# A change to a kernel

A Trainium2 kernel in raw Bass. Each change is traced through the code before it is run; then its result is given, and at the end why.

## The inputs

From the reference program:

~~~python
kernel_name = 'mk_sandwich_d1_jaxref_r4_e9ebc0'
_drawn_inputs = setup_inputs
def setup_inputs(seed: int=0):
    np.random.seed(seed)
    _w = jnp.asarray
    def _L0_attn_setup():
        import jax, jax.numpy as jnp
        import numpy as np
        B, S, HIDDEN = (2, 512, 1024)
        TP = 2
        PART = HIDDEN // TP
        NUM_HEADS = 16 // TP
        HEAD_DIM = PART // NUM_HEADS
        MASKED_BIAS = -10000.0
        key = jax.random.key(seed)
        k_x, k_wq, k_bq, k_wo, k_bo = jax.random.split(key, 5)
        x = jax.random.normal(k_x, (B, S, HIDDEN), dtype=jnp.float32)
        w_qkv = jax.random.normal(k_wq, (3 * PART, HIDDEN), dtype=jnp.float32) * 0.02
        b_qkv = jax.random.normal(k_bq, (3 * PART,), dtype=jnp.float32) * 0.02
        w_o = jax.random.normal(k_wo, (HIDDEN, PART), dtype=jnp.float32) * 0.02
        b_o = jax.random.normal(k_bo, (HIDDEN,), dtype=jnp.float32) * 0.02
        return {'x': x, 'w_qkv': w_qkv, 'b_qkv': b_qkv, 'w_o': w_o, 'b_o': b_o}
    _L0_attn_in = _L0_attn_setup()
    def _L0_ffn_setup():
        import jax, jax.numpy as jnp
        import numpy as np
        RANKS = (8, 16, 32, 64)
        TOPK = 1
        SCALING = 1.0 / 4
        key = jax.random.key(seed)
        ks = jax.random.split(key, 7)
        D_IN, D_OUT, MAX_R, N_RANKS = (1024, 1024, 64, len(RANKS))
        B_, S_ = (4, 512)
        return {'hidden_states': jax.random.normal(ks[0], (B_, S_, D_IN), jnp.float32), 'W': jax.random.normal(ks[1], (D_OUT, D_IN), jnp.float32) * 0.02, 'b': jax.random.normal(ks[2], (D_OUT,), jnp.float32) * 0.02, 'A': jax.random.normal(ks[3], (MAX_R, D_IN), jnp.float32) * 0.02, 'B': jnp.zeros((D_OUT, MAX_R), jnp.float32) + jax.random.normal(ks[4], (D_OUT, MAX_R), jnp.float32) * 0.02, 'gate_w': jax.random.normal(ks[5], (N_RANKS, D_IN), jnp.float32) * 0.02, 'gate_b': jax.random.normal(ks[6], (N_RANKS,), jnp.float32) * 0.02}
    _L0_ffn_in = _L0_ffn_setup()
    _d = {'L0_attn_x': _L0_attn_in['x'], 'L0_attn_w_qkv': _L0_attn_in['w_qkv'], 'L0_attn_b_qkv': _L0_attn_in['b_qkv'], 'L0_attn_w_o': _L0_attn_in['w_o'], 'L0_attn_b_o': _L0_attn_in['b_o'], 'L0_ffn_W': _L0_ffn_in['W'], 'L0_ffn_b': _L0_ffn_in['b'], 'L0_ffn_A': _L0_ffn_in['A'], 'L0_ffn_B': _L0_ffn_in['B'], 'L0_ffn_gate_w': _L0_ffn_in['gate_w'], 'L0_ffn_gate_b': _L0_ffn_in['gate_b']}
    _x0 = _d['L0_attn_x']
    _d['L0_attn_x'] = jax.random.normal(jax.random.fold_in(jax.random.key(seed), 1), (8, 512, 1024), dtype=_x0.dtype)
    del _x0
    return _d
def setup_inputs(seed=0):
    import zlib
    import numpy as np
    out = dict(_drawn_inputs(seed))
    spreads = {}
    factors = {'L0_ffn_b': 3.238, 'L0_ffn_gate_b': 22.242}
    for name, (base, spread) in spreads.items():
        noise = np.random.default_rng([zlib.crc32(name.encode()), seed]).standard_normal(out[name].shape)
        drawn = base * np.exp(spread * noise) if base else spread * noise
        out[name] = jnp.asarray(drawn.astype(out[name].dtype))
    for name, factor in factors.items():
        out[name] = (out[name] * factor).astype(out[name].dtype)
    return out
~~~

## The kernel

This version passes the check below. Parts that the changes do not touch are left out, as marked.

~~~python
from collections import namedtuple
from contextlib import ExitStack
import concourse.bass as bass
from concourse import mybir
ALU = mybir.AluOpType
ACT = mybir.ActivationFunctionType
AX = mybir.AxisListType
F32 = mybir.dt.float32
F32R = mybir.dt.float32r
U32 = mybir.dt.uint32
# ... lines 11 to 17 stand in the diff
            return ctx.enter_context(nc.sbuf_tensor(name, shape, dt))
# ... lines 19 to 23 left out
class Output:
    AHEAD = 4
    def __init__(self, nc, ctx, whole, S, D, PART, R, NAG):
        def sb(name, shape, dt, c=ctx):
            return c.enter_context(nc.sbuf_tensor(name, shape, dt))
        def sem(name):
            return whole.enter_context(nc.semaphore(name))
        KD, KV = D // P, PART // P
        self.R, self.KV = R, KV
# ... lines 33 to 96 left out
def attention_phase(nc, whole, x, wqkvT, bqk, bv, valsT, wl_late, vals_stored, ps_o, C, W, woT, bo, wagT, BT, gb):
    NB, S, D = x.shape
    E = wqkvT.shape[1]
    PART = E // 3
    HD = 64
    NH = PART // HD
    NPAIR = NH // 2
    KD = D // P
    NT = S // P
    assert NT == 4 and NH == 8 and S == 512
    PT_OFF = [0, 512, 896, 1152]
    PT_N = 1280
# ... lines 109 to 115 stand in the diff
        ([("v", 2, 0, WHOLE)], [("v", 3, 0, WHOLE)]),
# ... lines 117 to 141 left out
    with ExitStack() as ctx:
        def sb(name, shape, dt, c=ctx):
            return c.enter_context(nc.sbuf_tensor(name, shape, dt))
        def sem(name):
            return whole.enter_context(nc.semaphore(name))
# ... lines 147 to 161 left out
        with ExitStack() as early:
# ... lines 163 to 168 stand in the diff
        masked = sb("masked", [P, 1], F32)
        cnt = sb("cnt", [P, 4], F32)
        bqk_s = sb("bqk_s", [P, 2 * NPAIR], F32)
        bv_s = sb("bv_s", [HD, NH], F32)
        stats = sb("stats", [P, NT, 12], F32)
        mv = sb("mv", [P, NT, 2], F32)
        var_eps = sb("var_eps", [P, NT], F32)
        rstd = sb("rstd", [P, NT], F32)
        nmean = sb("nmean", [P, NT], F32)
        shift0 = sb("shift0", [P, 1], F32)
        mone = sb("mone", [P, 1], F32)
        hold = sb("hold", [1, 15], F32)
        nm = sb("nm", [P, 2, 4], F32)
        acc = sb("acc", [P, 2, 4], F32)
        wm = sb("wm", [P, 2, 4], F32)
# ... lines 184 to 190 stand in the diff
        ps_v = ctx.enter_context(nc.psum_tensor("ps_v", [P, 512], F32))
        x_landed = [sem(f"x_landed{i}") for i in range(NT)]
# ... lines 193 to 202 left out
        xn_ready = sem("xn_ready")
# ... lines 204 to 210 stand in the diff
        x_full = sem("x_full")
# ... lines 212 to 223 left out
        q_low = sem("q_low")
# ... lines 225 to 230 stand in the diff
        mask_done = sem("mask_done")
        max_done = sem("max_done")
        nm_ready = sem("nm_ready")
        exp_done = sem("exp_done")
# ... lines 235 to 241 stand in the diff
        vlo_done = sem("vlo_done")
        vals_ready = sem("vals_ready")
# ... lines 244 to 261 stand in the diff
        W_CHUNKS = [[k] for k in range(KD)] + [[k, k + 1] for k in range(0, KD, 2)]
# ... lines 263 to 406 left out
        def gpsimd(pool):
            def layernorm(t, b):
                n, q = 4 * b + t, t
                pool.wait_ge(mv_ready, n + 1)
                pool.tensor_tensor(var_eps[:, q:q + 1], mv[:, q, 1:2], eps[:, :], ALU.add).then_inc(ve_done, 1)
# ... lines 412 to 414 left out
                pool.drain()
                if isinstance(b, int) and n == 0:
                    pool.tensor_tensor(shift0[:, :], nmean[:, q:q + 1], rstd[:, q:q + 1], ALU.mult).then_inc(x0_shift, 1)
                    return
                at = x_tile(t, b)
                pool.tensor_scalar(at, at, nmean[:, q:q + 1], rstd[:, q:q + 1], ALU.add, ALU.mult)\
                    .then_inc(xn_ready, 1)
            def denominator(h, b):
                H, q = 8 * b + h, h % 2
                pool.wait_ge(exp_done, H + 1)
                pool.tensor_tensor(cw[:, q, :], wm[:, q, :], cnt[:, :], ALU.mult).then_inc(cw_done, 1)
                pool.wait_ge(cw_done, H + 1)
                pool.tensor_tensor(den[:, q, :], cw[:, q, :], acc[:, q, :], ALU.add).then_inc(den_ready, 1)
# ... lines 428 to 446 stand in the diff
                    if g == 0 or t == 1:
                        pool.wait_ge(x_hi_act, 6 * b + 4 * g + t - 5)
                    else:
                        pool.wait_ge(q_full, 4 * b)
                        pool.wait_ge(x_raw, 8 * b - 6 + 2 * t)
                        pool.tensor_tensor(hold[:, 1 + t:2 + t], mone[0:1, :], mone[0:1, :], ALU.mult)
                        pool.tensor_scalar(x_place(xTh, t, g), x_turned(t, b, g), 1.0, 1.0, ALU.mult, ALU.mult)\
                            .then_inc(x_hi_pool, 1)
                        pool.wait_ge(x_hi_pool, 2 * b + t - 3)
                    pool.tensor_tensor(x_place(xTl, t, g), x_turned(t, b, g), x_place(xTh, t, g).bitcast(F32),
                                       ALU.subtract).then_inc(x_lo_pool, 1)
# ... lines 458 to 470 left out
            def next_low(n):
                _, _, raw_place, hi, lo = W.chunks[n]
                pool.wait_ge(next_hi, n + 1)
                pool.tensor_tensor(lo, raw_place, hi.bitcast(F32), ALU.subtract).then_inc(next_lo_pool, 1)
            def tile_scale(c, row, n):
                pool.wait_ge(W.mv_ready[c], n + 1)
                pool.tensor_tensor(W.var_eps[row], W.mv[row][:, 1:2], eps[:, :], ALU.add)
                pool.drain()
                pool.tensor_tensor(W.rstd[row], W.var_eps[row], mhalf[:, :], ALU.pow)
                pool.drain()
# ... lines 481 to 488 left out
            def last_body(b):
                turns = ((W.z_done, 2), (W.zf_done, 2), (W.out_done, 2), (W.x2_full, 2), (W.x1_done, 2),
                         (W.out_stored[0], 16), (W.out_stored[1], 16), (W.f_done, 3))
                for at, (done, turn) in enumerate(turns):
                    pool.memset(hold[:, 5 + at:6 + at], 0.0).then_inc(done, turn)
# ... lines 494 to 521 left out
            for i in range(NT):
                pool.memset(cnt[:, i:i + 1], float(S - (i + 1) * P)).then_inc(consts, 1)
# ... lines 524 to 530 stand in the diff
            pool.wait_ge(consts, 13)
# ... lines 532 to 535 left out
            for t in range(NT):
                layernorm(t, 0)
            pool.wait_ge(w_hi, 1)
            pool.tensor_tensor(wl_chunk(0), raw_chunk(0), wh_chunk(0).bitcast(F32), ALU.subtract).then_inc(w0_lo, 1)
# ... lines 540 to 542 left out
        def vector(dve):
            def layernorm_stats(t, b):
# ... lines 545 to 550 left out
                dve.drain()
                dve.bn_aggr(mv[:, q, :], stats[:, q, :]).then_inc(mv_ready, 1)
            def x0_low(t):
                for g in range(2):
                    dve.wait_ge(x0_hi, 2 * t + g + 1)
                    dve.tensor_tensor(x_place(xTl, t, g), x0_bank(t, g)[:, :].rearrange("p (k t) -> p k t", k=4),
                                      x_place(xTh, t, g).bitcast(F32), ALU.subtract).then_inc(x_lo_dve, 1)
# ... lines 558 to 560 left out
            def x_low(g, b):
                for t in ((2, 3) if g == 0 else (0,)):
                    dve.wait_ge(x_hi_act, 6 * b + 4 * g + t - 5)
                    dve.tensor_tensor(x_place(xTl, t, g), x_turned(t, b, g), x_place(xTh, t, g).bitcast(F32),
                                      ALU.subtract).then_inc(x_lo_dve, 1)
            def p_lo(h, g, b):
                n = PT_GROUP[g][1] // P
                dve.wait_ge(t_hi, 3 * (8 * b + h) + g + 1)
                dve.tensor_tensor(LOW_GROUPS[g].rearrange("p (n c) -> p n c", n=n),
                                  ps_t[g % 2][:, 0:n * P].rearrange("p (n c) -> p n c", n=n),
                                  HIGH_GROUPS[g].bitcast(F32), ALU.subtract).then_inc(t_lo, 1)
# ... lines 572 to 579 left out
            def k_lo(p, b):
                dve.wait_ge(k_high, 4 * b + p + 1)
                for s in range(2):
                    own = slice(0, HD) if s == 0 else slice(HD, P)
                    last = dve.scalar_tensor_tensor(
                        out=kst[p % 2][own, s, 1, :], in0=k_bank(p, b)[own, :],
                        scalar=bqk_s[own, NPAIR + p:NPAIR + p + 1],
# ... lines 587 to 595 stand in the diff
                dve.wait_ge(s_done, H + 1)
                dve.memset(hold[:, 0:1], 0.0).then_inc(held, 1)
                m = maskf[:, :].bitcast(U32)
                diag = ps_s[:, 384:1536].rearrange("p (i c) -> p i c", c=384)[:, :, 0:P]
                dve.copy_predicated(diag, m.unsqueeze(1).to_broadcast([P, 3, P]),
                                    masked[:, :].unsqueeze(1).to_broadcast([P, 3, P])).then_inc(mask_done, 1)
                dve.copy_predicated(ps_s[:, 896:1024], m, masked[:, :].to_broadcast([P, P])).then_inc(mask_done, 1)
# ... lines 603 to 609 left out
            def reciprocal(h, b):
                dve.wait_ge(den_ready, 8 * b + h + 1)
                dve.reciprocal(rden[:, h % 2, :], den[:, h % 2, :]).then_inc(rden_ready, 1)
            def vals_sum(h, b):
# ... lines 614 to 616 left out
                dve.scalar_tensor_tensor(out=vt[0:HD, :], in0=ps_v[0:HD, :], scalar=bv_s[:, h:h + 1],
                                         in1=vt[HD:P, :], op0=ALU.add, op1=ALU.add).then_inc(vals_ready, 1)
            def next_low(n):
                _, _, raw_place, hi, lo = W.chunks[n]
                dve.wait_ge(next_hi, n + 1)
                dve.tensor_tensor(lo, raw_place, hi.bitcast(F32), ALU.subtract).then_inc(next_lo, 1)
            def tile_vals_low(n):
                dve.wait_ge(W.v_hi, n + 1)
                dve.tensor_tensor(W.vl[:, n % 2, :, :], W.vraw[:, n % 2, :, :], W.vh[:, n % 2, :, :].bitcast(F32),
                                  ALU.subtract).then_inc(W.v_ready, 1)
            def tile_out(n, half, statistics=True):
# ... lines 628 to 631 left out
                dve.tensor_tensor(W.y[n][:, cols], ps_j[half][:, :], W.bo_s[:, cols], ALU.add).then_inc(W.y_done, 1)
                if not statistics:
                    return
                dve.drain()
                dve.bn_stats(W.stats[0][:, 6 * half:6 * half + 6], W.y[n][:, cols])
                if half == 1:
                    dve.drain()
                    dve.bn_aggr(W.mv[n], W.stats[0]).then_inc(W.mv_ready[0], 1)
            def tile_statistics(n):
# ... lines 641 to 643 left out
                dve.drain()
                dve.bn_aggr(W.mv[4], W.stats[1]).then_inc(W.mv_ready[1], 1)
            def product_statistics(n):
                for half in range(2):
                    dve.bn_stats(W.stats[0][:, 6 * half:6 * half + 6], W.y[n][:, PART * half:PART * half + PART])
                dve.drain()
                dve.bn_aggr(W.mv[n], W.stats[0]).then_inc(W.mv_ready[0], 1)
            def tile_low():
                for g in range(2):
                    dve.wait_ge(W.x2_hi, g + 1)
                    dve.tensor_tensor(W.x2Tl[0][:, 4 * g:4 * g + 4, :],
                                      ps_s[:, 512 * g:512 * g + 512].rearrange("p (k t) -> p k t", k=4),
                                      W.x2Th[0][:, 4 * g:4 * g + 4, :].bitcast(F32), ALU.subtract).then_inc(W.x2_lo, 1)
            def lows(h, part, b):
                for kind, p, row, ks in between(BETWEEN, h, part, b):
                    if ks is not FIRST:
                        {"q": q_lo, "k": k_lo, "v": v_lo}[kind](p, row)
            def body(b):
# ... lines 662 to 667 stand in the diff
                        x_low(0, b + 1)
# ... lines 669 to 692 left out
                    if h not in SOON:
# ... lines 694 to 699 stand in the diff
                        x_low(1, b + 1)
            def last_body(b):
# ... lines 702 to 707 left out
                p_lo(0, 0, b)
# ... lines 709 to 716 stand in the diff
                reciprocal(2, b)
# ... lines 718 to 799 left out
        def scalar(act):
# ... lines 801 to 810 left out
            def x_back(t, g, b):
                act.wait_ge(x_full, 8 * b - 7 + 2 * t + g)
                act.activation(x_half(t, b, g), x_bank(t, g)[:, :], ACT.Copy).then_inc(x_raw, 1)
            def x_high(g, b):
# ... lines 815 to 818 left out
                for t in range(4 if g == 0 else 2):
                    act.wait_ge(x_raw, 8 * b - 7 + 2 * t + g)
                    act.activation(x_place(xTh, t, g), x_turned(t, b, g), ACT.Copy).then_inc(x_hi_act, 1)
            def p_hi(h, g, b):
                n = PT_GROUP[g][1] // P
# ... lines 824 to 833 stand in the diff
                    own = slice(0, HD) if s == 0 else slice(HD, P)
# ... lines 835 to 837 left out
            def k_hi(p, b):
                act.wait_ge(k_full, 4 * b + p + 1)
                for s in range(2):
                    own = slice(0, HD) if s == 0 else slice(HD, P)
                    last = act.activation(kst[p % 2][own, s, 0, :], k_bank(p, b)[own, :], ACT.Identity,
                                          bias=bqk_s[own, NPAIR + p:NPAIR + p + 1])
# ... lines 844 to 849 stand in the diff
                H, q = 8 * b + h, h % 2
                act.wait_ge(nm_ready, H + 1)
                act.activation(wm[:, q, 0:3], nm[:, q, 0:3], ACT.Exp, bias=masked[:, :])
                for i in range(NT):
                    n = (i + 1) * P
                    last = act.activation(pr[:, q, S_OFF[i]:S_OFF[i] + n], ps_s[:, S_OFF[i]:S_OFF[i] + n], ACT.Exp,
                                          bias=nm[:, q, i:i + 1], accum_out=acc[:, q, i:i + 1])
# ... lines 857 to 863 stand in the diff
                what, _, raw_place, hi, _ = W.chunks[n]
                act.wait_ge(next_landed[n], 32 if what == "B" else 16)
                act.activation(hi, raw_place, ACT.Copy).then_inc(next_hi, 1)
            def tile_vals_high(n):
# ... lines 868 to 870 left out
                act.activation(W.vh[:, n % 2, :, :], W.vraw[:, n % 2, :, :], ACT.Copy).then_inc(W.v_hi, 1)
            def tile_norm(out_, in_, c, row, done, n=0):
# ... lines 873 to 875 left out
                for half in range(2):
                    cols = slice(PART * half, PART * half + PART)
                    act.activation(out_[:, cols], in_[:, cols], ACT.Identity, scale=W.rstd[row], bias=W.shift[row])\
                        .then_inc(done, 1)
# ... lines 880 to 885 left out
            def highs(h, part, b):
                for kind, p, row, ks in between(BETWEEN, h, part, b):
                    if ks is not FIRST:
                        {"q": q_hi, "k": k_hi, "v": v_hi}[kind](p, row)
            def backs(h, place, b):
                for t, g in turned(h, place):
# ... lines 892 to 899 stand in the diff
                        x_high(0, b + 1)
# ... lines 901 to 903 left out
                    if h < NH and h not in LATE_EXPS:
# ... lines 905 to 926 left out
# ... lines 927 to 932 stand in the diff
# ... lines 933 to 937 left out
# ... lines 938 to 945 stand in the diff
# ... lines 946 to 948 left out
# ... lines 949 to 955 stand in the diff
# ... lines 956 to 959 left out
# ... lines 960 to 966 stand in the diff
                p_hi(3, 1, b)
# ... lines 968 to 974 stand in the diff
# ... lines 975 to 977 left out
# ... lines 978 to 984 stand in the diff
                vals_lo_part(4, b)
                tile_vals_high(3)
# ... lines 987 to 993 stand in the diff
                p_hi(6, 0, b)
# ... lines 995 to 1001 stand in the diff
                p_hi(7, 0, b)
# ... lines 1003 to 1009 stand in the diff
                tile_vals_high(4)
            def split_w(n):
                act.wait_ge(w_landed[n % RAW], 16 * (n // RAW + 1))
                act.activation(wh_chunk(n), raw_chunk(n), ACT.Copy).then_inc(w_hi, 1)
# ... lines 1014 to 1029 left out
            with act.Fori(0, NB - 1) as b:
                body(b)
            last_body(NB - 1)
        def last_low(dve):
            _, _, raw_place, hi, lo = W.chunks[W.B]
            dve.wait_ge(next_hi, W.B + 1)
            dve.tensor_tensor(lo, raw_place, hi.bitcast(F32), ALU.subtract).then_inc(next_lo, 1)
# ... lines 1037 to 1066 stand in the diff
                if o <= at < o + n:
                    last = pe.transpose(ps_t[g % 2][:, at - o:at - o + P],
                                        pr[:, h % 2, S_OFF[i] + j * P:S_OFF[i] + (j + 1) * P], ident[:, :])
# ... lines 1070 to 1077 stand in the diff
            def transpose_x0(t):
# ... lines 1079 to 1089 left out
            def transpose_x(t, g, b):
                pe.wait_ge(xn_ready, 4 * b + t + 1)
                if (t, g) == (0, 0):
                    pe.wait_ge(v_low, 4 * b)
# ... lines 1094 to 1105 left out
            def bank_free(kind, p, b, last):
                if kind == "k":
                    if p == 3 and not last:
                        pe.wait_ge(x_raw, 8 * b + 4)
                    elif p == 2:
                        pe.wait_ge(v_low, 4 * b + 3)
# ... lines 1112 to 1121 left out
            def project(kind, p, b, ks, last=False):
                ps = (k_bank if kind == "k" else q_bank)(p, b)
                first = isinstance(b, int) and b == 0 and p < 2
# ... lines 1125 to 1127 left out
                if (kind, p) == ("k", 0) and not first:
# ... lines 1129 to 1132 left out
                    for w, xT in ((wh, xTh), (wl, xTh), (wh, xTl)):
# ... lines 1134 to 1136 left out
                        for k in ks:
                            done = pe.matmul(ps[:, :], w[:, k, c:c + P], xT[:, k, :],
                                             start=(k == 0 and w is wh and xT is xTh),
                                             stop=(k == KD - 1 and xT is xTl), skip_group_check=True)
                else:
                    for k in ks:
                        for w, xT in ((wh, xTh), (wh, xTl), (wl, xTh)):
                            done = pe.matmul(ps[:, :], w[:, k, c:c + P], xT[:, k, :],
                                             start=(k == 0 and w is wh and xT is xTh), stop=(k == KD - 1 and w is wl),
                                             skip_group_check=True)
# ... lines 1147 to 1150 left out
            def chunk(k, w, xT, first=0, last=S):
                for kind, ps in (("k", ps_j[0]), ("q", ps_j[1])):
                    c = (kind == "k") * PART
                    done = pe.matmul(ps[:, first:last], w[:, k, c:c + P], xT[:, k, first:last],
# ... lines 1155 to 1158 left out
            def project_v(t, b, ks):
# ... lines 1160 to 1168 left out
                for k in ks:
                    w_high = wh_v[:, k, :]
                    for xT, w in ((xTh, w_high), (xTh, wl_values(k)), (xTl, w_high)):
                        done = pe.matmul(ps_j[t % 2][:, :], xT[:, k, t * P:(t + 1) * P], w,
# ... lines 1173 to 1191 left out
            def tile_product(n, half, ks):
                if ks[0] == 0:
                    pe.wait_ge(W.v_ready, n + 1)
                    if n == 0:
                        pe.wait_ge(next_lo, W.KV - 1)
                        pe.wait_ge((k_low, q_low)[half], 4 * NB)
                    else:
                        pe.wait_ge(W.y_done, 2 * n - 1 + half)
                for k in ks:
                    if (n, half, k) == (0, 0, W.KV - 1):
                        pe.wait_ge(next_lo, W.KV)
                    for a, w in ((W.vh, W.woh), (W.vh, W.wol), (W.vl, W.woh)):
                        done = pe.matmul(ps_j[half][:, :], a[:, n % 2, k, :], w[:, k, PART * half:PART * half + PART],
                                         start=(k == 0 and a is W.vh and w is W.woh), stop=(k == W.KV - 1 and a is W.vl))
                if ks[-1] == W.KV - 1:
                    done.then_inc(W.o_full, 1)
            def transpose_tile():
                pe.wait_ge(exp_done, 8 * NB)
                for g in range(2):
                    pe.wait_ge(W.x2n_ready, g + 1)
                    for k in range(4):
                        done = pe.transpose(ps_s[:, 512 * g + k * P:512 * g + (k + 1) * P],
                                            W.x2n[:, (4 * g + k) * P:(4 * g + k + 1) * P], ident[:, :])
                    done.then_inc(W.x2_full, 1)
            def step(kind, p, row, ks, last):
                if kind == "v":
                    project_v(p, row, ks)
                else:
# ... lines 1220 to 1232 stand in the diff
            def body(b):
                for h in range(SLOTS):
                    if h < NH and h != BEHIND and h not in AHEAD:
                        scores(h, b)
                    steps(h, 0, b)
# ... lines 1238 to 1246 left out
                    steps(h, 1, b)
                    turns(h, 2, b)
                    if h + 1 in AHEAD:
                        scores(h + 1, b)
# ... lines 1251 to 1265 stand in the diff
                        transpose_p(pe, h - 1, 0, b)
                        transpose_p(pe, h - 1, 1, b)
                    if h < 4:
                        steps(h, 1, b, True)
                    else:
                        tile_product(h - 4, 0, whole)
                    if h + 1 < NH:
# ... lines 1273 to 1281 stand in the diff
                transpose_p(pe, NH - 1, 0, b)
                transpose_p(pe, NH - 1, 1, b)
                tile_product(3, 1, whole[3:])
            pe.wait_ge(consts, 15)
            for t in range(NT - 1):
# ... lines 1287 to 1295 left out
            pe.wait_ge(x0_hi, 2 * NT)
# ... lines 1297 to 1299 left out
            pe.wait_ge(x_lo_dve, 2 * NT)
# ... lines 1301 to 1309 left out
            pe.wait_ge(w_ready, len(W_CHUNKS) - 1)
# ... lines 1311 to 1318 stand in the diff
    R = W.R
# ... lines 1320 to 1328 left out
    KD = D // P
    KV = PART // P
    H = 512
    LAST_PIECES = [(0, H), (H, H + H // 2), (H + H // 2, D)]
    with ExitStack() as ctx:
        def sb(name, shape, dt, c=ctx):
            return c.enter_context(nc.sbuf_tensor(name, shape, dt))
        def sem(name):
            return whole.enter_context(nc.semaphore(name))
# ... lines 1338 to 1460 left out
        def vector(dve, last_low):
# ... lines 1462 to 1466 left out
            def attention_out(b, i):
                n, at = 4 * b + i, y[i % 4]
# ... lines 1469 to 1508 left out
            def v_low(b, i):
# ... lines 1510 to 1575 left out
        def scalar(act):
# ... lines 1577 to 1597 left out
            def v_high(b, i):
                act.wait_ge(v_landed[i % 2], 16 * (2 * b + i // 2 + 1))
                act.wait_ge(o_full, 2 * (4 * b + i) - 2)
                act.activation(vh[:, i % 2, :, :], vraw[:, i % 2, :, :], ACT.Copy).then_inc(v_hi, 1)
            def u_transposed(n):
                act.wait_ge(ut_full, n + 1)
                act.activation(uT[:, :], ps_u[:, 0:P], ACT.Copy).then_inc(ut_ready, 1)
# ... lines 1605 to 1632 left out
            act.activation(ident_r[:, :], C.ident[:, :], ACT.Copy).then_inc(ident_ready, 1)
            second_norm(0, 1)
            body(0, False, True)
# ... lines 1636 to 1642 stand in the diff
                for half in range(2):
                    pe.wait_ge(y_done, 2 * n - 1 + half)
                    cols = slice(H * half, H * half + H)
                    for k in range(KV):
                        for a, w in ((vh, woh), (vh, wol), (vl, woh)):
                            last = pe.matmul(ps_o[:, half, :], a[:, i % 2, k, :], w[:, k, cols],
                                             start=(k == 0 and a is vh and w is woh), stop=(k == KV - 1 and a is vl))
# ... lines 1650 to 1675 left out
            def ffn(b, i, last_tiles, first=False):
# ... lines 1677 to 1680 left out
                for m, g in enumerate(BANK_ORDER):
                    cols = slice(GW * g, GW * g + GW)
                    pe.wait_ge(f_done, 3 * n + m + 1)
                    for k in range(KD):
                        if m == 0 and k in LOW_READY:
                            pe.wait_ge(next_lo, KV + LOW_READY[k])
                        elif m == 0 and k >= KD - 2:
                            pe.wait_ge(next_lo_pool, 5 + k - (KD - 2))
                        for a, w in ((xh, wagh), (xh, wagl), (xl, wagh)):
                            last = pe.matmul(ps_f[:, g, 0:GW], a[:, k, :], w[:, k, cols],
                                             start=(k == 0 and a is xh and w is wagh), stop=False,
# ... lines 1692 to 1699 stand in the diff
                            pe.wait_ge(us_ready, n + 1)
                            if first:
# ... lines 1702 to 1715 left out
                else:
                    pe.wait_ge(ut_ready, n + 1)
                    pe.wait_ge(next_lo, KV + 3)
# ... lines 1719 to 1729 left out
def build(nc, valsT, wl_late, out, x, wqkvT, bqk, bv, woT, bo, wagT, bf, gb, BT):
    with ExitStack() as whole:
        C = Constants(nc, whole, gb.shape[0], x.shape[1])
        with ExitStack() as room:
            W = Output(nc, room, whole, *x.shape[1:], woT.shape[0], BT.shape[0], wagT.shape[1])
        vals_stored = whole.enter_context(nc.semaphore("vals_stored"))
        ps_o = whole.enter_context(nc.psum_tensor("ps_o", [P, 2, 512], F32))
        attention = attention_phase(nc, whole, x, wqkvT, bqk, bv, valsT, wl_late, vals_stored, ps_o, C, W, woT, bo, wagT, BT,
                                    gb)
        output = output_phase(nc, whole, x, valsT, vals_stored, ps_o, C, W, bf, out)
# ... lines 1740 to 1749 left out
        def _(dve):
            attention.vector(dve)
            output.vector(dve, attention.last_low)
        @block.scalar
        def _(act):
            attention.scalar(act)
            output.scalar(act)
# ... lines 1757 to 1763 stand in the diff
    import concourse.bacc as bacc
# ... lines 1765 to 1768 left out
    part = b_qkv.shape[0] // 3
    arrays = {
        "x": c(x),
        "wqkvT": c(np.asarray(L0_attn_w_qkv).T),
        "bqk": c(b_qkv[:2 * part].reshape(-1, P).T),
        "bv": c(b_qkv[2 * part:].reshape(-1, 64).T),
# ... lines 1775 to 1777 left out
        "bf": c(L0_ffn_b),
# ... lines 1779 to 1785 stand in the diff
    wl_late = nc.dram_tensor("wl_late", (P, 2, part), F32, kind="Internal").ap()
    out = nc.dram_tensor("out", x.shape, F32, kind="ExternalOutput").ap()
    build(nc, valsT, wl_late, out, **aps)
    r = run_bass_kernel_spmd(nc, [{f"in_{k}": a for k, a in arrays.items()}], core_ids=[0])
    return r.results[0]["out"]
~~~

## The check

Each version is built for the chip and then run in the instruction-level simulator with its race detector on. The run must end, and the outputs must be finite and agree with the reference within bounds. A version can fail by a data race, a semaphore race, a deadlock, NaN or inf, wrong values, a read of memory that it has not written, or a refusal by the build. The simulator fills memory that was never written with NaN and refuses most reads of bytes that still belong to an earlier tile.

## Change 1, to the kernel above

~~~diff
--- before.py
+++ after.py
@@ -11,7 +11,7 @@
 P = 128
 EPS = 1e-5
 MASKED = -10000.0
-Programs = namedtuple("Programs", "sync gpsimd vector scalar tensor last_transposes last_weights last_values last_low", defaults=(None,) * 4)
+Programs = namedtuple("Programs", "sync gpsimd vector scalar tensor last_transposes last_values last_low", defaults=(None,) * 3)
 class Constants:
     def __init__(self, nc, ctx, NG, S):
         def sb(name, shape, dt):
@@ -109,7 +109,7 @@
     PT_GROUP = [(0, 512), (512, 512), (1024, 256)]
     PT_BLOCKS = [(i, j, PT_OFF[j] + (i - j) * P) for j in range(NT) for i in range(j, NT)]
     S_OFF = {3: 0, 2: 512, 0: 896, 1: 1024}
-    W_STEP, HIGH_AT, DIAGONAL_AT, LOW_AT, ROOM = 5, (11, 1, 4, 15), 6, 16, 26
+    LOW_AT, DIAGONAL_AT, ROOM = 10, 20, 26
     WHOLE, FIRST, SECOND = range(KD), range(KD // 2), range(KD // 2, KD)
     BETWEEN = [
         ([("v", 0, 0, WHOLE), ("v", 1, 0, WHOLE)], []),
@@ -163,6 +163,10 @@
             raw = sb("raw", [P, RAW, 2 * PART], F32, early)
         v = sb("v", [P, NT, NH, 2 * HD], F32R)
         PT = sb("PT", [P, ROOM * P], F32R)
+        totals = sb("totals", [P, NH, 2 * HD], F32R)
+        vsum = sb("vsum", [P, PART], F32)
+        vsum_h = sb("vsum_h", [P, PART], F32R)
+        vsum_l = sb("vsum_l", [P, PART], F32R)
         ones = sb("ones", [P, 2], F32R)
         pr = sb("pr", [P, 2, PT_N], F32)
         maskf = sb("maskf", [P, P], F32)
@@ -184,7 +188,7 @@
         cw = sb("cw", [P, 2, 4], F32)
         den = sb("den", [P, 2, 4], F32)
         rden = sb("rden", [P, 2, 4], F32)
-        wn = sb("wn", [P, 2, 4], F32)
+        wn = sb("wn", [P, 2, 4], F32R)
         ps_s = ctx.enter_context(nc.psum_tensor("ps_s", [P, 3 * 512], F32))
         ps_j = [ps_o[:, i, :] for i in range(2)]
         ps_t = [ctx.enter_context(nc.psum_tensor(f"ps_t{i}", [P, 512], F32)) for i in range(2)]
@@ -204,7 +208,6 @@
         t_full = [sem(f"t_full{i}") for i in range(2)]
         t_hi = sem("t_hi")
         t_lo = sem("t_lo")
-        wt_ready = sem("wt_ready")
         x0_full = sem("x0_full")
         x0_hi = sem("x0_hi")
         x0_lo = sem("x0_lo")
@@ -225,6 +228,12 @@
         v_full = sem("v_full")
         v_high = sem("v_high")
         v_low = sem("v_low")
+        vsum_ready = sem("vsum_ready")
+        vsum_high = sem("vsum_high")
+        vsum_low = sem("vsum_low")
+        totals_full = sem("totals_full")
+        totals_high = sem("totals_high")
+        totals_low = sem("totals_low")
         k_dup = [sem(f"k_dup{i}") for i in range(2)]
         s_done = sem("s_done")
         held = sem("held")
@@ -235,7 +244,6 @@
         cw_done = sem("cw_done")
         den_ready = sem("den_ready")
         rden_ready = sem("rden_ready")
-        wn_done = sem("wn_done")
         d_ready = sem("d_ready")
         p_ready = sem("p_ready")
         pv_done = sem("pv_done")
@@ -244,18 +252,11 @@
         next_landed = [sem(f"next_landed{n}") for n in range(len(W.chunks))]
         next_hi = sem("next_hi")
         next_lo, next_lo_pool = W.next_lo, W.next_lo_pool
-        def blocks(first, *steps):
-            whole_room = PT[:, :]
-            return bass.AP(tensor=whole_room.tensor, offset=first * P,
-                           ap=[whole_room.ap[0], *([step * P, count] for step, count in steps), [1, P]])
-        HIGH_ROWS = [blocks(HIGH_AT[0], (1, 4)), blocks(0, (1, 4)), blocks(0, (HIGH_AT[2], 2), (W_STEP, 2)),
-                     blocks(0, (W_STEP, 4))]
+        HIGH_ROWS = [PT[:, PT_OFF[j]:PT_OFF[j] + (NT - j) * P] for j in range(NT)]
         LOW_ROWS = [PT[:, LOW_AT * P + PT_OFF[j]:LOW_AT * P + PT_OFF[j] + (NT - j) * P] for j in range(NT)]
-        P32 = HIGH_AT[2] + W_STEP
-        HIGH_GROUPS = [blocks(HIGH_AT[0], (1, 4)), blocks(HIGH_AT[1], (1, 4)), blocks(P32, (HIGH_AT[3] - P32, 2))]
+        HIGH_GROUPS = [PT[:, o:o + n] for o, n in PT_GROUP]
         LOW_GROUPS = [PT[:, LOW_AT * P + o:LOW_AT * P + o + n] for o, n in PT_GROUP]
-        W_SPREAD = blocks(0, (W_STEP, 3))
-        W_DIAGONAL = PT[:, DIAGONAL_AT * P:(DIAGONAL_AT + 3) * P]
+        DIAGONALS = [PT[:, (DIAGONAL_AT + 3 * q) * P:(DIAGONAL_AT + 3 * q + 3) * P] for q in range(2)]
         xf = x.rearrange("b s d -> (b s) d")
         vf = valsT.rearrange("b c t -> (b c) t")
         ident, mhalf, eps, vt = C.ident, C.mhalf, C.eps, C.vt
@@ -428,19 +429,21 @@
             def weights(h, b):
                 H, q = 8 * b + h, h % 2
                 pool.wait_ge(rden_ready, H + 1)
-                pool.tensor_tensor(wn[:, q, :], wm[:, q, :], rden[:, q, :], ALU.mult).then_inc(wn_done, 1)
+                pool.tensor_tensor(wn[:, q, :], wm[:, q, :], rden[:, q, :], ALU.mult)
             def diagonal(h, b):
                 H, q = 8 * b + h, h % 2
-                pool.wait_ge(wn_done, H + 1)
-                pool.wait_ge(wt_ready, 1 + H)
-                pool.tensor_tensor(W_DIAGONAL.rearrange("p (i t) -> p i t", i=3),
+                pool.wait_ge(pv_done, H + 1)
+                pool.tensor_tensor(DIAGONALS[q].rearrange("p (i t) -> p i t", i=3),
                                    ident[:, :].unsqueeze(1).to_broadcast([P, 3, P]),
-                                   wn[:, q, 0:3].unsqueeze(2).to_broadcast([P, 3, P]), ALU.mult).then_inc(d_ready, 1)
+                                   wn[:, q, 0:3].bitcast(F32).unsqueeze(2).to_broadcast([P, 3, P]), ALU.mult)\
+                    .then_inc(d_ready, 1)
             def normalise(h, b):
                 H, q = 8 * b + h, h % 2
+                pool.drain()
                 for i in range(NT):
                     at = pr[:, q, S_OFF[i]:S_OFF[i] + (i + 1) * P]
-                    last = pool.tensor_scalar(at, at, rden[:, q, i:i + 1], 1.0, ALU.mult, ALU.mult)
+                    last = pool.tensor_scalar(at, at, rden[:, q, i:i + 1], wn[:, q, i:i + 1].bitcast(F32),
+                                              ALU.mult, ALU.subtract)
                 last.then_inc(p_ready, 1)
             def split_x(g, b, tiles):
                 for t in tiles:
@@ -524,7 +527,7 @@
             pool.memset(wm[:, :, :], 0.0).then_inc(consts, 1)
             pool.memset(ones[:, :].bitcast(F32), 1.0).then_inc(consts, 1)
             pool.memset(hold[:, 1:2], 0.0).then_inc(vals_ready, 1)
-            pool.memset(hold[:, 14:15], 0.0).then_inc(wt_ready, 1)
+            pool.memset(hold[:, 14:15], 0.0).then_inc(pv_done, 2)
             pool.memset(hold[:, 2:3], 0.0).then_inc(vals_stored, 16)
             pool.memset(hold[:, 0:1], 0.0).then_inc(held, 1)
             pool.memset(hold[:, 13:14], 0.0).then_inc(xn_ready, 1)
@@ -587,9 +590,22 @@
                         in1=kst[p % 2][own, s, 0, :].bitcast(F32), op0=ALU.add, op1=ALU.subtract)
                 last.then_inc(k_low, 1)
             def v_lo(t, b):
+                if t > 0:
+                    dve.wait_ge(v_full, 4 * b + t + 1)
+                    dve.wait_ge(v_low, 4 * b + t)
+                    done = dve.tensor_tensor(vsum[:, :], ps_j[t % 2][:, :], vsum[:, :], ALU.add)
+                    if t == NT - 1:
+                        done.then_inc(vsum_ready, 1)
                 dve.wait_ge(v_high, 4 * b + t + 1)
                 dve.tensor_tensor(v[:, t, :, HD:2 * HD], ps_j[t % 2][:, :].rearrange("p (h c) -> p h c", h=NH),
                                   v[:, t, :, 0:HD].bitcast(F32), ALU.subtract).then_inc(v_low, 1)
+            def vsum_lo(b):
+                dve.wait_ge(vsum_high, b + 1)
+                dve.tensor_tensor(vsum_l[:, :], vsum[:, :], vsum_h[:, :].bitcast(F32), ALU.subtract).then_inc(vsum_low, 1)
+            def totals_lo(b):
+                dve.wait_ge(totals_high, b + 1)
+                dve.tensor_tensor(totals[:, :, HD:2 * HD], ps_t[1][:, :].rearrange("p (h c) -> p h c", h=NH),
+                                  totals[:, :, 0:HD].bitcast(F32), ALU.subtract).then_inc(totals_low, 1)
             def scores_max(h, b):
                 H, q = 8 * b + h, h % 2
                 dve.wait_ge(held, 1 + H)
@@ -662,6 +678,8 @@
                 for h in range(SLOTS):
                     if h < NH and h != BARE + 1:
                         scores_max(h, b)
+                    if h == 2:
+                        totals_lo(b)
                     if 1 <= h <= 3:
                         layernorm_stats(0 if h == 1 else h, b + 1)
                     if h == X_SLOT:
@@ -694,6 +712,8 @@
                         lows(h, 0, b)
                     if h != BARE:
                         lows(h, 1, b)
+                    if h == 1:
+                        vsum_lo(b)
                     if 1 <= h <= NH and h not in (BARE, BARE + 1):
                         p_lo(h - 1, 2, b)
                     if h == X_SLOT:
@@ -709,8 +729,10 @@
                 p_lo(0, 1, b)
                 reciprocal(1, b)
                 v_lo(3, b)
+                vsum_lo(b)
                 p_lo(0, 2, b)
                 scores_max(2, b)
+                totals_lo(b)
                 vals_sum(0, b)
                 p_lo(1, 0, b)
                 p_lo(1, 1, b)
@@ -824,10 +846,13 @@
                 act.wait_ge(t_full[g % 2], 2 * (8 * b + h) + g // 2 + 1)
                 act.activation(HIGH_GROUPS[g], ps_t[g % 2][:, 0:n * P].rearrange("p (n c) -> p n c", n=n), ACT.Copy)\
                     .then_inc(t_hi, 1)
-            def masked_spread(h, b):
-                act.wait_ge(t_full[1], 2 * (8 * b + h) + 2)
-                act.activation(W_SPREAD, ps_t[1][:, 0:3 * P].rearrange("p (n c) -> p n c", n=3), ACT.Copy)\
-                    .then_inc(wt_ready, 1)
+            def vsum_hi(b):
+                act.wait_ge(vsum_ready, b + 1)
+                act.activation(vsum_h[:, :], vsum[:, :], ACT.Copy).then_inc(vsum_high, 1)
+            def totals_hi(b):
+                act.wait_ge(totals_full, b + 1)
+                act.activation(totals[:, :, 0:HD], ps_t[1][:, :].rearrange("p (h c) -> p h c", h=NH), ACT.Copy)\
+                    .then_inc(totals_high, 1)
             def q_hi(p, b):
                 act.wait_ge(q_full, 4 * b + p + 1)
                 for s in range(2):
@@ -844,6 +869,8 @@
                 last.then_inc(k_high, 1)
             def v_hi(t, b):
                 act.wait_ge(v_full, 4 * b + t + 1)
+                if t == 0:
+                    act.activation(vsum[:, :], ps_j[0][:, :], ACT.Copy)
                 act.activation(v[:, t, :, 0:HD], ps_j[t % 2][:, :].rearrange("p (h c) -> p h c", h=NH), ACT.Copy)\
                     .then_inc(v_high, 1)
             def exps(h, b):
@@ -857,7 +884,7 @@
                 last.then_inc(exp_done, 1)
             def vals_lo_part(h, b):
                 H = 8 * b + h
-                act.wait_ge(pv_done, H + 1)
+                act.wait_ge(pv_done, H + 3)
                 act.wait_ge(vals_ready, 1 + H)
                 act.activation(vt[HD:P, :], ps_v[HD:P, :], ACT.Copy).then_inc(vlo_done, 1)
             def next_high(n):
@@ -892,8 +919,8 @@
                     x_back(t, g, b + 1)
             def body(b):
                 for h in range(SLOTS):
-                    if h >= 2:
-                        masked_spread(h - 2, b)
+                    if h == 2:
+                        totals_hi(b)
                     if h == BARE + 2:
                         highs(h - 1, 0, b)
                     if h == X_SLOT:
@@ -927,6 +954,8 @@
                     backs(h, 2, b)
                     if h not in (3, BARE):
                         highs(h, 1, b)
+                    if h == 1:
+                        vsum_hi(b)
                     if 1 <= h <= NH and h not in (BARE, BARE + 1):
                         p_hi(h - 1, 2, b)
             def last_body(b):
@@ -938,8 +967,9 @@
                 p_hi(0, 0, b)
                 p_hi(0, 1, b)
                 v_hi(3, b)
+                vsum_hi(b)
                 p_hi(0, 2, b)
-                masked_spread(0, b)
+                totals_hi(b)
                 exps(2, b)
                 vals_lo_part(0, b)
                 p_hi(1, 0, b)
@@ -949,7 +979,6 @@
                 next_high(1)
                 next_high(2)
                 p_hi(1, 2, b)
-                masked_spread(1, b)
                 q_hi(2, b)
                 exps(3, b)
                 p_hi(2, 0, b)
@@ -960,7 +989,6 @@
                 next_high(3)
                 p_hi(2, 2, b)
                 tile_vals_high(1)
-                masked_spread(2, b)
                 q_hi(3, b)
                 exps(4, b)
                 p_hi(3, 0, b)
@@ -968,7 +996,6 @@
                 vals_lo_part(2, b)
                 p_hi(3, 2, b)
                 next_high(W.wag[0])
-                masked_spread(3, b)
                 next_high(W.wag[1])
                 exps(5, b)
                 p_hi(4, 0, b)
@@ -978,7 +1005,6 @@
                 p_hi(4, 2, b)
                 for k in (2, 3):
                     next_high(W.wag[k])
-                masked_spread(4, b)
                 exps(6, b)
                 p_hi(5, 0, b)
                 p_hi(5, 1, b)
@@ -987,7 +1013,6 @@
                 tile_norm(W.z, W.y[0], 0, 0, W.z_done)
                 p_hi(5, 2, b)
                 next_high(W.wag[4])
-                masked_spread(5, b)
                 for k in (5, 6):
                     next_high(W.wag[k])
                 exps(7, b)
@@ -995,7 +1020,6 @@
                 p_hi(6, 1, b)
                 vals_lo_part(5, b)
                 p_hi(6, 2, b)
-                masked_spread(6, b)
                 tile_norm(W.x2n, W.x1[0], 1, 4, W.x2n_ready)
                 next_high(W.wag[7])
                 tile_high()
@@ -1003,7 +1027,6 @@
                 p_hi(7, 1, b)
                 vals_lo_part(6, b)
                 p_hi(7, 2, b)
-                masked_spread(7, b)
                 tile_norm(W.z, W.y[1], 0, 1, W.z_done, 1)
                 vals_lo_part(7, b)
                 next_high(W.B)
@@ -1037,30 +1060,32 @@
         def values(pe, h, b):
             H = 8 * b + h
             pe.wait_ge(t_lo, 3 * H + 3)
-            pe.wait_ge(wt_ready, 1 + H + 1)
             if h == 0:
                 pe.wait_ge(v_low, 4 * b + 4)
             pe.wait_ge(vals_ready, 1 + H)
             for j in range(NT):
-                pe.matmul(ps_v[:, :], v[:, j, h, :], HIGH_ROWS[j], start=(j == 0), stop=False, skip_group_check=True)
-                last = pe.matmul(ps_v[:, j * P:], v[:, j, h, :], LOW_ROWS[j], start=False, stop=(j == NT - 1),
-                                 skip_group_check=True)
-            last.then_inc(pv_done, 1)
-        def masked_weights(pe, h, b):
-            H = 8 * b + h
+                for rows in (HIGH_ROWS[j], LOW_ROWS[j]):
+                    pe.matmul(ps_v[:, j * P:], v[:, j, h, :], rows, start=(j == 0 and rows is HIGH_ROWS[0]), stop=False,
+                              skip_group_check=True)
             pe.wait_ge(d_ready, H + 1)
-            pe.wait_ge(t_lo, 3 * H + 2)
-            pe.matmul(ps_t[1][:, 0:3 * P], ones[:, 0:1].to_broadcast([P, P]), W_DIAGONAL,
-                      start=True, stop=True).then_inc(t_full[1], 1)
+            if h == 0:
+                pe.wait_ge(totals_low, b + 1)
+            pe.matmul(ps_v[:, 0:3 * P], totals[:, h, :], DIAGONALS[h % 2], start=False, stop=True,
+                      skip_group_check=True).then_inc(pv_done, 1)
+        def value_totals(pe, b):
+            pe.wait_ge(vsum_low, b + 1)
+            pe.wait_ge(t_lo, 3 * 8 * b + 2)
+            for part in (vsum_h, vsum_l):
+                last = pe.matmul(ps_t[1][:, :], ones[:, 0:1].to_broadcast([P, P]), part[:, :],
+                                 start=(part is vsum_h), stop=(part is vsum_l))
+            last.then_inc(totals_full, 1)
         def transpose_p(pe, h, g, b):
             H = 8 * b + h
             if g == 0:
                 pe.wait_ge(p_ready, H + 1)
                 if h > 0:
                     pe.wait_ge(t_lo, 3 * H)
-            elif g == 1:
-                pe.wait_ge(wt_ready, 1 + H)
-            else:
+            elif g == 2:
                 pe.wait_ge(t_lo, 3 * H + 1)
             o, n = PT_GROUP[g]
             for i, j, at in PT_BLOCKS:
@@ -1070,8 +1095,6 @@
             last.then_inc(t_full[g % 2], 1)
         def last_transposes(pe):
             transpose_p(pe, NH - 1, 2, NB - 1)
-        def last_weights(pe):
-            masked_weights(pe, NH - 1, NB - 1)
         def last_values(pe):
             values(pe, NH - 1, NB - 1)
         def tensor(pe):
@@ -1220,13 +1243,13 @@
                     project(kind, p, row, ks, last)
             def steps(h, part, b, last=False):
                 items = between(BETWEEN_LAST if last else BETWEEN, h, part, b)
-                if part == 0 and h >= 2 and len(items) == 1:
+                if part == 0 and h == 2:
                     kind, p, row, ks = items[0]
                     items = [(kind, p, row, ks[:len(ks) // 2]), (kind, p, row, ks[len(ks) // 2:])]
                 for n, (kind, p, row, ks) in enumerate(items):
                     step(kind, p, row, ks, last)
-                    if n == 0 and part == 0 and h >= 2:
-                        masked_weights(pe, h - 2, b)
+                    if n == 0 and part == 0 and h == 2:
+                        value_totals(pe, b)
             def turns(h, place, b):
                 for t, g in turned(h, place):
                     transpose_x(t, g, b + 1)
@@ -1251,15 +1274,13 @@
                     if 1 <= h <= NH:
                         transpose_p(pe, h - 1, 2, b)
             def last_body(b):
-                whole, first, second = range(W.KV), range(W.KV // 2), range(W.KV // 2, W.KV)
+                whole = range(W.KV)
                 scores(0, b)
                 for h in range(NH):
                     if h < 5:
                         steps(h, 0, b, True)
                     else:
-                        tile_product(h - 5, 1, first)
-                        masked_weights(pe, h - 2, b)
-                        tile_product(h - 5, 1, second)
+                        tile_product(h - 5, 1, whole)
                     if h >= 2:
                         values(pe, h - 2, b)
                     if h >= 1:
@@ -1273,9 +1294,7 @@
                         scores(h + 1, b)
                     if h >= 1:
                         transpose_p(pe, h - 1, 2, b)
-                tile_product(3, 1, whole[:1])
-                masked_weights(pe, NH - 2, b)
-                tile_product(3, 1, whole[1:2])
+                tile_product(3, 1, whole[:2])
                 values(pe, NH - 2, b)
                 transpose_tile()
                 tile_product(3, 1, whole[2:3])
@@ -1311,8 +1330,7 @@
             with pe.Fori(0, NB - 1) as b:
                 body(b)
             last_body(NB - 1)
-        return Programs(sync, gpsimd, vector, scalar, tensor, last_transposes, last_weights, last_values,
-                        last_low)
+        return Programs(sync, gpsimd, vector, scalar, tensor, last_transposes, last_values, last_low)
 def output_phase(nc, whole, x, valsT, vals_stored, ps_o, C, W, bf, out):
     NB, S, D = x.shape
     PART = valsT.shape[1]
@@ -1636,7 +1654,7 @@
             with act.Fori(1, NB - 1) as b:
                 body(b, False)
             body(NB - 1, True)
-        def tensor(pe, last_transposes, last_weights, last_values):
+        def tensor(pe, last_transposes, last_values):
             def attention_product(b, i):
                 n = 4 * b + i
                 pe.wait_ge(v_ready, n + 1)
@@ -1692,8 +1710,6 @@
                                              skip_group_check=True)
                         if first and g == 2 and k == 0:
                             last_transposes(pe)
-                        if first and g == 2 and k == 2:
-                            last_weights(pe)
                         if first and g == 2 and k == KD // 2:
                             last_values(pe)
                         if g == 1 and k == (0 if last_tiles else KD - 3):
@@ -1757,7 +1773,7 @@
         @block.tensor
         def _(pe):
             attention.tensor(pe)
-            output.tensor(pe, attention.last_transposes, attention.last_weights, attention.last_values)
+            output.tensor(pe, attention.last_transposes, attention.last_values)
 def kernel(L0_attn_x, L0_attn_w_qkv, L0_attn_b_qkv, L0_attn_w_o, L0_attn_b_o, L0_ffn_W, L0_ffn_b, L0_ffn_A,
            L0_ffn_B, L0_ffn_gate_w, L0_ffn_gate_b):
     import numpy as np
@@ -1779,7 +1795,7 @@
         "gb": c(L0_ffn_gate_b),
         "BT": c(np.asarray(L0_ffn_B).T),
     }
-    nc = bacc.Bacc("TRN2", target_bir_lowering=False, num_devices=1)
+    nc = bacc.Bacc("TRN2", target_bir_lowering=False, num_devices=1, dynamic_dma_scratch_size=1024)
     aps = {k: nc.dram_tensor(f"in_{k}", a.shape, mybir.dt.from_np(a.dtype), kind="ExternalInput").ap()
            for k, a in arrays.items()}
     valsT = nc.dram_tensor("valsT", (x.shape[0], part, x.shape[1]), F32, kind="Internal").ap()
~~~

### Trace

1. Hunks in order.
- `Programs` loses `last_weights`; its defaults go from 4 to 3.
- `LOW_AT, DIAGONAL_AT, ROOM = 10, 20, 26` gives a plain PT layout.
- New SBUF: `totals`, `vsum`, `vsum_h`, `vsum_l`. `wn` becomes F32R.
- `wt_ready` and `wn_done` go; six `vsum_*`/`totals_*` semaphores come.
- HIGH rows and groups become contiguous, and there are two `DIAGONALS`.
- Pool: `weights` has no increment, `diagonal` waits on `pv_done`, and `normalise` drains and subtracts `wn`. The seed of 1 on `wt_ready` becomes 2 on `pv_done`.
- Vector: `v_lo` accumulates `vsum` from `ps_j`; `vsum_lo` and `totals_lo` are new.
- Scalar: `masked_spread` goes; `vsum_hi` and `totals_hi` come. `v_hi(0)` also copies to `vsum`, and `vals_lo_part` waits for H+3.
- Tensor: `values` ends with a totals × diagonal matmul; `value_totals` writes `ps_t[1]`; `masked_weights` goes. `steps` splits only at h == 2.
- Build: `dynamic_dma_scratch_size=1024`.

2. Algebra. Does the result stay the same? `normalise` gives `p*rden - wn` on all blocks up to the diagonal. The final matmul adds `wn * total(V)` over all 512 keys. Inside the stored blocks the two `wn` terms cancel, and outside them `wn` remains. `exps` writes only `wm[:, q, 0:3]` and the memset leaves `wm` column 3 at 0, so three diagonals (columns 0:384) suffice. Both uses read the same F32R-rounded `wn`, so the cancellation has no rounding mismatch. The values agree.

3. Shapes and room. High blocks are 0..9, low 10..19 and diagonals 20..22 and 23..25, which fills 26 exactly. `totals[:, h, :]` is [128, 128] and `DIAGONALS` is [128, 384], into `ps_v[:, 0:384]`. `value_totals` writes 512 fp32, one bank. `start` is true once, on `HIGH_ROWS[0]` over all 512 columns, and everything after it accumulates.

4. Space. New bytes per partition are 4096 + 3×2048 = 10240. The scratch is now requested at 1024; the Trainium skill puts the reserved ring at 16 KiB, so about 15 KiB would be released against 10 KiB. The full total is not printed, but the net movement is downwards.

5. `pv_done` numbering. The seed is 2. `diagonal(H)` waits for H+1: H=0 needs 1, H=1 needs 2, H=2 needs 3 (`values(0)` done). A middle head, H=10, needs 11, so nine products, heads 0..8, are complete. The slot q was last read by head H−2, which fits exactly. `vals_lo_part(H)` needs H+3 = 2 + (H+1) products, which is its own. The old wait was for the spread of H−1, a later event, so the new wait adds no cycle through this edge.

6. Removed waits on PT. The high part is rewritten by `p_hi(H)` after `t_full`. The printed order puts `values(h - 2)` before `transpose_p(h - 1, ...)`, and matmuls complete in program order, so `t_full` implies that the reads have ended. `p_lo` follows `t_hi`. Closed for `last_body`; the middle of `body` is left out.

7. `ps_t[1]`. `value_totals` waits for `t_lo` 24b+2, so `p_lo(0, 1)` has finished. `totals_hi` waits for `totals_full`, and `totals_lo` for `totals_high`. `values(0)` waits for `totals_low` b+1 and stands before `transpose_p(1, 1)`. The dropped `wt_ready` wait at g == 1 is covered by this, and by `t_lo` 3H for other heads.

8. `wn` on Pool. `weights` writes it without an increment; `normalise` drains first. Whether `diagonal` stands after that drain lies in left-out lines. No finding is drawn from it.

9. `steps` at h == 2 takes only `items[0]`. Whether that slot has exactly one item is in a left-out table line. No finding.

10. `vsum` bytes. ACT writes it in `v_hi(0)`, ahead of the instruction that raises `v_high` to 4b+1. DVE `v_lo(0)` waits for that and raises `v_low` to 4b+1. `v_lo(1)` waits for `v_low` 4b+1 before adding. Trips t=2 and t=3 wait for 4b+2 and 4b+3. `vsum_ready` comes at t=3, then `vsum_high`, then `vsum_low`. Next batch: `v_hi(0, b+1)` waits for `v_full`, which PE raises after `value_totals(b)`, itself behind `vsum_low`. The SBUF side closes.

11. PSUM side of the same addition. Which engines touch `ps_j[t % 2]` once the bank is full? For b=0, t=1, PE raises `v_full` to 2. ACT runs `act.wait_ge(v_full, 4 * b + t + 1)`, value 2, then copies `ps_j[1]` into `v`. DVE runs `dve.wait_ge(v_full, 4 * b + t + 1)`, the same value 2, and `dve.wait_ge(v_low, 4 * b + t)`, value 1, then reads `ps_j[1][:, :]` in the add. Does the second wait order them? `v_low` 1 is the vector engine's own `v_lo(0)`; it says nothing about `v_hi(1)`. The wait for `v_high` 2 comes only after the add. ACT has no wait for the add either.

12. So for t=1, 2 and 3 of every batch, a ScalarE read and a VectorE read cover all 128 partitions of one bank with no order. The Trainium skill's PSUM page states that any two different engines on the same bank and quadrant collide, ScalarE-read with VectorE-read included, with an error and wrong data. Earlier, `v_lo` read the bank only behind `v_high`. `q`/`k`, `p_lo`, `x0_low` and the new `totals_lo` keep that high-then-low order; this add breaks it. Whether one engine happens to be late is timing, not order.

13. Queue order in the last body: ACT `v_hi(3)`, `vsum_hi`, `p_hi(0, 2)`, `totals_hi`, `exps(2)`; DVE `v_lo(3)`, `vsum_lo`, `p_lo(0, 2)`, `scores_max(2)`, `totals_lo`. PE has issued `scores(2)` in slot 1 and `value_totals` in slot 2, before `values(0)`. No cycle appears in the printed parts.

14. Weighing. The algebra, PT reuse, semaphore numbers and `vsum` hand-offs close. The one open hazard is the unordered pair of reads of `ps_j[t % 2]`, first met at t=1 of the first batch. The forecast is a PSUM bank conflict. The remaining doubt is whether the detector reports two reads; the unseen Pool order and slot table add a little more.

Verdict before the run: it fails with a data race (chance of passing: 42 in 100).

### Result

The version failed with a data race.

~~~text
PsumBankConflict: PSUM bank conflict (core 0): DVE READ(ps_o) and the earlier Activation READ(ps_o) both use PSUM bank 1, partitions 0-31, and nothing orders them: the earlier instruction is Activation instruction #38 and engine DVE is only synchronized with Activation instructions through #37.
Prior Instruction I-2821 : ACT Activation wait:S[v_full]>=R[Activation_tmp_2818] out=[dt.float32r@v_set+1024:[[4096, 128], [128, 8], [1, 64]]] in=[dt.float32@ps_o_set+512:[[1024, 128], [1, 512]], 0, 1, 0] func=ActivationFunctionType.Copy  update:S[v_high]++1
Current Instruction I-1279 : DVE TensorTensor wait:S[v_low]>=R[DVE_tmp_1271] out=[dt.float32@vsum_set:[[512, 128], [1, 512]]] in=[dt.float32@ps_o_set+512:[[1024, 128], [1, 512]], dt.float32@vsum_set:[[512, 128], [1, 512]]] op=AluOpType.add 
~~~

## Trying a fix

Steps 11 and 12 found this fault. The message's DVE `TensorTensor` is the `vsum` add at t=1, I-1279; Activation instruction #38, I-2821, is the copy in `v_hi(1)`. Both read bank 1. The add must wait for that copy's `v_high` increment.

~~~diff
--- before.py
+++ after.py
@@ -592,5 +592,5 @@
             def v_lo(t, b):
                 if t > 0:
-                    dve.wait_ge(v_full, 4 * b + t + 1)
+                    dve.wait_ge(v_high, 4 * b + t + 1)
                     dve.wait_ge(v_low, 4 * b + t)
                     done = dve.tensor_tensor(vsum[:, :], ps_j[t % 2][:, :], vsum[:, :], ALU.add)
~~~

`v_high` at 4b+t+1 is raised by the copy that reads the same bank, itself behind `v_full`, so the add follows both the product and the copy for t=1, 2 and 3. No cycle arises: `v_lo` already needed that count before `v_low`, and `vsum_hi` follows `v_hi(3)`. No count or space changes. The remaining risk is a later fault hidden by this one, such as the Pool order around `wn` or the slot table in left-out lines. Chance of passing: 77 in 100.

The patched version deadlocked.

~~~text
DeadlockException: Deadlock detected!
simulate(): machine quiescent with 32 timeline(s) still parked — deadlock:
  core 0 I-1395: parked on SemWait { wait: SyncWait { sync_type: semaphore, id: 151, ant_name: Some("t_hi"), wait_mode: sem_ge_reg, wait_value: None, wait_reg: Some("DVE_tmp_1392") }, receive_overhead_ns: 7 }
  core 0 I-2877: parked on SemWait { wait: SyncWait { sync_type: semaphore, id: 150, ant_name: Some("t_full1"), wait_mode: sem_ge_reg, wait_value: None, wait_reg: Some("Activation_tmp_2872") }, receive_overhead_ns: 8 }
  core 0 I-2879: parked on DeviceAcquire { device: Engine { engine: Activation, component: WAIT_STAGE }, role: OTHER, parts: DeviceParts { mask: 65535, mode: 0 } }
  core 0 I-4044: parked on DeviceAcquire { device: Engine { engine: PE, component: WAIT_STAGE }, role: OTHER, parts: DeviceParts { mask: 65535, mode: 0 } }
[cut]
~~~

### A second try, on top of the first

The first fault is gone: the bank conflict no longer shows, and the run now reaches a deadlock that it hid. The message is cut, but it shows Activation I-2877 parked on `t_full1`, and DVE I-1395 on `t_hi`. With H = 8b+h, `p_hi` at g=1 waits for `t_full[1]` at 2H+1. That count held while each head raised it twice: `transpose_p` at g=1 and `masked_weights`. Change 1 removed the second raise, and `value_totals` raises `totals_full` instead. So H=0 needs 1 and gets 1, but H=1 needs 3 and can get only 2. The DVE wait likely follows from the missing `t_hi`. `t_full[0]` still rises twice a head, at g=0 and g=2. The repair must count one raise a head for `t_full[1]`, and two for `t_full[0]`.

~~~diff
--- before.py
+++ after.py
@@ -844,5 +844,5 @@
             def p_hi(h, g, b):
                 n = PT_GROUP[g][1] // P
-                act.wait_ge(t_full[g % 2], 2 * (8 * b + h) + g // 2 + 1)
+                act.wait_ge(t_full[g % 2], (2 - g % 2) * (8 * b + h) + g // 2 + 1)
                 act.activation(HIGH_GROUPS[g], ps_t[g % 2][:, 0:n * P].rearrange("p (n c) -> p n c", n=n), ACT.Copy)\
                     .then_inc(t_hi, 1)
~~~

The wait becomes H+1 at g=1, exactly the transposes of heads 0 to H, and stays 2H+1 and 2H+2 at g=0 and g=2. `t_hi` and `t_lo` still rise three times a head, so their counts hold. No space changes. Later heads now run for the first time: the remaining doubts are the Pool order of `diagonal` against the drain, the slot table behind `items[0]`, and any left-out wait on the renumbered `pv_done`. Chance of passing: 76 in 100.

The patched version passed the check.

The run confirms both waits together; the run before it tested the first patch alone, while the second patch never ran without it. The patched version was not run on a chip. The patch cures both faults and gives up only the overlap of the `vsum` add with ACT's copy, which was the conflict itself. The first forecast's "No cycle arises" holds for its own edit, but the program still had a cycle at `t_full[1]`.

## Why change 1 failed

The PSUM page of the Trainium skill decides the first fault: two engines on one bank and quadrant collide, two reads included. Before the change, `v_lo` touched the bank only behind `v_high`. On a chip, if the two reads overlap in time, the error is raised and the colliding reads mostly return wrong data.

For the second, a wait may count only increments still made; it deadlocks on a chip too.

The trace in hindsight. The forecast was right about the data race. Steps 11 and 12 decided it.

Step 13's "No cycle appears in the printed parts" is false: in `last_body`, `p_hi(0, 1)` has H = 56 and waits for 113, while one raise a head leaves `t_full[1]` at 57 until PE passes the wait of `value_totals` for `t_lo` 170, which itself needs that `p_hi`. By the count the run already stalls at H = 1 of the first trip, where `values(1)` and `transpose_p(2, 0)` both wait for `t_lo` 6; the message does not print the head, and the order of these calls in `body` is left out. Step 14's "semaphore numbers ... close" is false for the same count, and so is its "The one open hazard". The trace never counted the increment removed with `masked_weights`; the patched version has this wait corrected.

The result settles the doubt about whether the detector reports two reads: it does. Steps 8 and 9 left the Pool order and the slot table open, as not printed, and the patched version passed without a change to either. Step 4's total and step 6's middle of `body` were also partly unseen.

To carry over. When a new access of a PSUM bank is added beside another engine's access of the same bank and quadrant, reads included, check that something orders the two, whichever goes first; a wait of both on the producer does not. When a removed block held an increment, recount every remaining wait on that semaphore.
